# A change to a kernel

A Trainium2 kernel in raw Bass. Each change is traced through the code before it is run; then its result is given, and at the end why.

## The inputs

From the reference program:

~~~python
kernel_name = 'mk_perceiver_d2_seqx_r4_9baca3'
~~~

The reference program's inputs, by name, type and shape:

~~~text
x: float32 [1, 128, 256]
ctx_1024: float32 [1, 12544, 256]
mask_BxSxS2_bf1: bool [1, 128, 12544]
L0_xattn_Wq: float32 [256, 256]
L0_xattn_Wkv: float32 [256, 512]
L0_xattn_Wo: float32 [256, 256]
L0_attn_Wq: float32 [256, 768]
L0_attn_Wk: float32 [256, 768]
L0_attn_Wv: float32 [256, 1536]
L0_attn_Wg: float32 [256, 1536]
L0_attn_Wo: float32 [1536, 256]
L0_attn_conv_q: float32 [768, 4]
L0_attn_conv_k: float32 [768, 4]
L0_attn_conv_v: float32 [1536, 4]
L0_attn_Wgk: float32 [256, 12]
L0_attn_Wb: float32 [256, 12]
L0_attn_b_b: float32 [12]
L0_attn_A_log: float32 [12]
L0_attn_dt_bias: float32 [12]
L0_attn_g_norm_weight: float32 [128]
L0_ffn_router_w: float32 [8, 256]
L0_ffn_router_b: float32 [8]
L0_ffn_expert_w: float32 [8, 256, 256]
L0_ffn_expert_b: float32 [8, 256]
L1_xattn_Wq: float32 [256, 256]
L1_xattn_bq: float32 [256]
L1_xattn_Wk: float32 [256, 256]
L1_xattn_bk: float32 [256]
L1_xattn_Wv: float32 [256, 256]
L1_xattn_bv: float32 [256]
L1_attn_Wqkv: float32 [768, 256]
L1_attn_Wout: float32 [256, 256]
L1_attn_Wgate: float32 [256, 256]
L1_attn_bgate: float32 [256]
L1_attn_decay_param: float32 [16]
L1_ffn_Wg: float32 [256, 8]
L1_ffn_bg: float32 [8]
L1_ffn_We: float32 [8, 256, 256]
L1_ffn_be: float32 [8, 256]
~~~

## The kernel

This version passes the check below. Parts that the changes do not touch are left out, as marked.

~~~python
from contextlib import ExitStack
import concourse.bass as bass
from concourse import mybir
F32 = mybir.dt.float32
BF16 = mybir.dt.bfloat16
U8 = mybir.dt.uint8
ALU = mybir.AluOpType
ACT = mybir.ActivationFunctionType
AX = mybir.AxisListType
P = 128
D = 256
DC = D // P
M = 12544
CT = 7
CH = CT * P
# ... lines 16 to 18 left out
HCH = CH // 2
NCH = M // CH
# ... lines 21 to 26 left out
H1, D1 = 16, 16
S1 = D1 ** -0.5
# ... lines 29 to 32 left out
KROWS = NJ * D1
KONES = KROWS + 3
VW = H1 * (D1 + 1) + D1 - 1
# ... lines 36 to 39 left out
TAPS = 4
# ... lines 41 to 46 left out
def build(nc, a, out):
# ... lines 48 to 50 left out
    def S(name):
        if name not in sems:
            sems[name] = nc.alloc_semaphore(name)
        return sems[name]
    def renew(keep):
# ... lines 56 to 58 left out
        with nc.Block() as block:
            @block.gpsimd
            def _(pool):
                pool.nop()
    def some(value):
        return not (isinstance(value, int) and value <= 0)
# ... lines 65 to 69 left out
    def wcols(w, c=DC):
        return w.rearrange("(c p) n -> p c n", c=c)
    def sb(st, name, shape, dt=F32):
        return st.enter_context(nc.sbuf_tensor(name, shape, dt))
# ... lines 74 to 79 left out
    with ctx:
        psum = ctx.enter_context(nc.psum_tensor("bank", [P, 8, 512], F32))
        bank = [psum[:, i, :] for i in range(8)]
# ... lines 83 to 85 left out
        ident = sb(keep, "ident", [P, P])
# ... lines 87 to 92 left out
        half = sb(keep, "half", [P, 2])
# ... lines 94 to 112 left out
        def ln_pe(pe, tag, b):
            pe.wait_ge(S(tag + "_xn"), 1)
            for k in range(DC):
                ins = pe.transpose(bank[b][:, k * P:(k + 1) * P], xn[:, k * P:(k + 1) * P], ident[:])
            ins.then_inc(S(tag + "_xnT"), 1)
        def ln_act(act, tag, b):
            act.wait_ge(S(tag + "_xnT"), 1)
            act.copy(hT[:].rearrange("p k t -> p (k t)"), bank[b][:, 0:D]).then_inc(S(tag + "_hT"), 1)
# ... lines 121 to 132 left out
        def load_later_weights(eng, part):
            def get(dst, src):
                eng.dma_start(dst, src).then_inc(S("gw_in"), 16)
            if part == 0:
                get(Wc[:, :, 0:KB * P], wcols(a["L0_attn_Wq"]))
                get(Wc[:, :, KB * P:2 * KB * P], wcols(a["L0_attn_Wk"]))
            elif part == 1:
                get(Wc[:, :, 2 * KB * P:], wcols(a["L0_attn_Wv"]))
            elif part == 2:
                get(Wg[:], wcols(a["L0_attn_Wg"]))
            elif part == 3:
                get(Wo[:], wcols(a["L0_attn_Wo"], NH))
            elif part == 4:
                get(Wgb[:, :, 0:NH], wcols(a["L0_attn_Wgk"]))
                get(Wgb[:, :, NH:], wcols(a["L0_attn_Wb"]))
            elif part == 5:
                get(convw[:, 0:KB], wcols(a["L0_attn_conv_q"], KB))
                get(convw[:, KB:2 * KB], wcols(a["L0_attn_conv_k"], KB))
                get(convw[:, 2 * KB:], wcols(a["L0_attn_conv_v"], VB))
            elif part == 6:
                get(gbias[:, 0:NH], a["L0_attn_dt_bias"].partition_broadcast(P))
                get(gbias[:, NH:], a["L0_attn_b_b"].partition_broadcast(P))
                get(nA[:], a["L0_attn_A_log"].partition_broadcast(P))
                get(gnw[:], a["L0_attn_g_norm_weight"].partition_broadcast(P))
            elif part == 7:
                eng.dma_start(ew[:], a["L0_ffn_expert_w"].rearrange("e (c p) d -> p (e c) d", p=P)
                              ).then_inc(S("ew0_in"), 16)
        GW_LOADS = 14
        WEIGHT_PARTS = 8
        xa = ExitStack()
        Wo0 = sb(xa, "Wo0", [P, DC, D])
        run0 = sb(xa, "run0", [P, 2, H0])
        acc0 = sb(xa, "acc0", [P, H0, D0 + 1])
        o0 = sb(xa, "o0", [P, D])
        oT0 = sb(xa, "oT0", [P, DC, P])
# ... lines 168 to 179 stand in the diff
        mask0 = sb(l0, "mask0", [P, 2, CH], U8)
        pen0 = sb(l0, "pen0", [P, CH], BF16)
        gate0 = sb(l0, "gate0", [P, 2])
        sc0 = sb(l0, "sc0", [P, 2, H0, CH])
        mx0 = sb(l0, "mx0", [P, H0, 2])
        top0 = sb(l0, "top0", [P, H0])
        neg0 = sb(l0, "neg0", [P, H0])
        dm0 = sb(l0, "dm0", [P, 2, H0])
        f0 = sb(l0, "f0", [P, 2, H0])
        den0 = sb(l0, "den0", [P, 2, H0, 2])
        pT0 = sb(l0, "pT0", [P, 2, H0 * P])
        ots0 = sb(l0, "ots0", [P, H0 // 2 * P])
        v1s = sb(l0, "v1s", [P, 2, CT, VW])
        kf = sb(l0, "kf", [P, 2, HW[0]])
        kt3 = [sb(l0, f"kt3{half}", [P, 3, DC, HW[half]], BF16) for half in range(2)]
        raw1 = v0[:, 1].rearrange("p t h d -> p (t h d)")[:, 0:3 * DC * D].rearrange("p (w c d) -> p w c d", w=3, c=DC)
        kscr = [nc.dram_tensor(f"kscr{half}", (NCH, NJ, P, DC, HW[half]), BF16).ap() for half in range(2)]
# ... lines 197 to 211 stand in the diff
                pool.memset(mhalf[:], -0.5).then_inc(S("mhalf"), 1)
                pool.wait_ge(S("mhalf"), 1)
                pool.memset(ident[:], 0.0).then_inc(S("ident"), 1)
                pool.wait_ge(S("ident"), nth("ident"))
                pool.affine_select(out=ident[:], in_=ident[:], compare_op=ALU.not_equal, fill=1.0, base=0,
                                              pattern=[[-1, P]], channel_multiplier=1).then_inc(S("ident"), 1)
                pool.wait_ge(S("ident"), nth("ident"))
                ln_pool(pool, "ln0")
                pool.memset(acc0[:], 0.0).then_inc(S("acc0"), 1)
                pool.memset(run0[:], LOWEST).then_inc(S("run0_lowest"), 1)
                v = v1s[:].rearrange("p s t w -> p (s t) w")
                pool.memset(v[:, :, 0:H1 * (D1 + 1)].rearrange("p t (h d) -> p t h d", h=H1)[:, :, :, D1],
                            1.0).then_inc(S("v1_ones"), 1)
                pool.memset(v[:, :, H1 * (D1 + 1):], 0.0).then_inc(S("v1_ones"), 1)
            @block.vector
            def _(dve):
                dve.wait_ge(S("x_in"), 16)
                ln_dve(dve, "ln0")
                dve.wait_ge(S("q0_psum"), 1)
                dve.tensor_scalar(q0[:].rearrange("p b q -> p (b q)"), bank[1][:, 0:D], S0, None,
                                  ALU.mult).then_inc(S("q0"), 1)
            @block.tensor
            def _(pe):
                pe.wait_ge(S("ident"), 2)
                ln_pe(pe, "ln0", 0)
                pe.wait_ge(S("ln0_hT"), 1)
                pe.wait_ge(S("wq0_in"), 16)
                for b in range(DC):
                    for k in range(DC):
                        ins = pe.matmul(bank[1][:, b * P:(b + 1) * P], Wq0[:, k, b * P:(b + 1) * P], hT[:, k, :],
                                        start=(k == 0), stop=(k == DC - 1))
# ... lines 243 to 251 stand in the diff
        ALL0 = tuple(op for before, after in PLAN0 for op in before + after)
        PRO0 = ALL0[0:8] + ("W0",) + ALL0[8:]
        KVO = tuple(op for op in ALL0 if op[0] in "KJV")
        NKV = len(KVO)
        def kv_bank(op, s):
            return KV[(s + KVO.index(op)) % 2]
        def kv_done(op, c):
            return NKV * c + KVO.index(op) + 1
        def steps(eng, step, last):
            step(0, 0, 0)
            with eng.Fori(0, (NCH - 2) // 2) as i:
                step(i * 2 + 1, 1, i)
                step(i * 2 + 2, 0, i + 1)
            last(NCH - 1, 1, (NCH - 2) // 2)
        with nc.Block() as block:
            @block.gpsimd
            def _(pool):
                pool.tensor_copy(identb[:], ident[:]).then_inc(S("identb"), 1)
                pool.wait_ge(S("identb"), nth("identb"))
                pool.memset(onesb[:], 1.0).then_inc(S("onesb"), 1)
                pool.wait_ge(S("onesb"), nth("onesb"))
                pool.memset(tri[:], 1.0).then_inc(S("tri"), 1)
                pool.wait_ge(S("tri"), nth("tri"))
                pool.affine_select(out=tri[:], in_=tri[:], compare_op=ALU.is_ge, fill=0.0, base=0,
                                              pattern=[[1, P]], channel_multiplier=-1).then_inc(S("tri"), 1)
                pool.wait_ge(S("tri"), nth("tri"))
                pool.memset(below[:], 1.0).then_inc(S("below"), 1)
                pool.wait_ge(S("below"), nth("below"))
                pool.affine_select(out=below[:], in_=below[:], compare_op=ALU.is_gt, fill=0.0, base=0,
                                              pattern=[[-1, P]], channel_multiplier=1).then_inc(S("below"), 1)
                pool.wait_ge(S("below"), nth("below"))
                pool.memset(level[:], 0.0).then_inc(S("masks"), 1)
                pool.wait_ge(S("masks"), nth("masks"))
                for n, z in enumerate(LEVELS[:-1]):
                    v = level[:, n].rearrange("p (b u) -> p b u", u=2 * z)
                    v = v[:, :, 0:z] if n else v[:, :, z:2 * z]
                    nb = P // (2 * z)
                    first = -z if n else 0
                    pool.memset(v, 1.0 if n else -1.0).then_inc(S("masks"), 1)
                    pool.wait_ge(S("masks"), nth("masks"))
                    pool.affine_select(out=v, in_=v, compare_op=ALU.is_ge, fill=0.0, base=first,
                                                  pattern=[[-2 * z, nb], [0, z]], channel_multiplier=1).then_inc(S("masks"), 1)
                    pool.wait_ge(S("masks"), nth("masks"))
                    pool.affine_select(out=v, in_=v, compare_op=ALU.is_ge, fill=0.0, base=z - 1 - first,
                                                  pattern=[[2 * z, nb], [0, z]], channel_multiplier=-1).then_inc(S("masks"), 1)
                    pool.wait_ge(S("masks"), nth("masks"))
                pool.memset(half[:], 0.0).then_inc(S("masks"), 1)
                pool.wait_ge(S("masks"), nth("masks"))
                for e in range(2):
                    pool.memset(half[e * DK:(e + 1) * DK, e:e + 1], 1.0).then_inc(S("masks"), 1)
                    pool.wait_ge(S("masks"), nth("masks"))
                def parts(c, k):
                    half, b = k // 2, k % 2
                    kh, f = kt3[half], kf[:, k % 2, 0:HW[half]]
                    pool.wait_ge(S("kvread0"), kv_done(f"J{k}", c))
                    if b == 0:
                        if some(48 * c):
                            pool.wait_ge(S(f"kscr{half}"), 48 * c)
                    pool.tensor_copy(kh[:, 0, b], f).then_inc(S("k11"), 1)
                    pool.wait_ge(S("k11"), 4 * c + k + 1)
                    pool.tensor_tensor(kh[:, 1, b], f, kh[:, 0, b], ALU.subtract).then_inc(S("k21"), 1)
                    pool.wait_ge(S("k21"), 4 * c + k + 1)
                    pool.tensor_tensor(f, f, kh[:, 0, b], ALU.subtract).then_inc(S("kr1"), 1)
                    pool.wait_ge(S("kr1"), 4 * c + k + 1)
                    pool.tensor_tensor(kh[:, 2, b], f, kh[:, 1, b], ALU.subtract).then_inc(S("k31"), 1)
                for c in range(NCH):
                    for k in range(4):
                        parts(c, k)
            @block.sync
# ... lines 321 to 328 stand in the diff
                def store_keys(c, half):
                    sp.wait_ge(S("k31"), 4 * c + 2 * half + 2)
                    for j, n in K_RUNS:
                        sp.dma_start(kscr[half][c, j:j + n].rearrange("k p b m -> p k (b m)"),
                                     kt3[half][:, 0:n].rearrange("p k b m -> p k (b m)")).then_inc(S(f"kscr{half}"), 16)
                def store_values(c):
                    sp.wait_ge(S("kvread0"), kv_done("V6", c))
# ... lines 336 to 350 stand in the diff
                    store_keys(c, 0)
                    store_values(c)
                    store_keys(c, 1)
                    if c + 2 < NCH:
                        load(c + 2, c % 2)
                    if c < WEIGHT_PARTS:
                        load_later_weights(sp, c)
                for half in range(2):
                    sp.wait_ge(S(f"kscr{half}"), 48 * NCH)
                    sp.wait_ge(S(f"vscr_{half}"), 16 * NCH // 2)
            @block.tensor
            def _(pe):
                def kv_free(op, c):
                    i = KVO.index(op)
                    if some(NKV * c + i - 1):
# ... lines 366 to 387 stand in the diff
                            ins = pe.matmul(bank[kv_bank(op, s)][:, 0:HCH], Wk0[:, i, b * P:(b + 1) * P],
# ... lines 389 to 405 stand in the diff
                                            ctxT0[:, i, HO[half]:HO[half] + HW[half]], start=(i == 0), stop=(i == DC - 1))
                        ins.then_inc(S("kv0"), 1)
                    elif op[0] == "S":
                        if isinstance(c, int) and c == 0:
# ... lines 410 to 418 stand in the diff
                                  kT0[r, h // 2, half * HCH:(half + 1) * HCH],
# ... lines 420 to 426 stand in the diff
                                            Wv01[:, i].rearrange("p w o -> p (w o)"),
                                            start=(i == 0), stop=(i == DC - 1))
                        ins.then_inc(S("kv0"), 1)
                def turn_exps(c, s, t):
                    pe.wait_ge(S("exp0"), 8 * c + (4 if (t + 1) * P <= HCH else 8))
                    if some(CT * c + t - 1):
                        pe.wait_ge(S("pT0"), CT * c + t - 1)
                    for h in range(H0):
                        ins = pe.transpose(bank[PT[(s + t) % 2]][:, h * P:(h + 1) * P],
                                           sc0[:, s, h, t * P:(t + 1) * P], ident[:])
                    ins.then_inc(S("pt0"), 1)
                def values(c, s, t):
                    pe.wait_ge(S("pT0"), CT * c + t + 1)
                    if t == 0:
                        if some(c):
                            pe.wait_ge(S("ots0"), c)
                    pe.wait_ge(S("kvread0"), kv_done(f"V{t}", c))
                    for h in range(H0):
                        ins = pe.matmul(bank[OT][h % 2 * D0:(h % 2 + 1) * D0, h // 2 * P:(h // 2 + 1) * P],
                                        v0[:, s, t, h, :], pT0[:, (s + t) % 2, h * P:(h + 1) * P],
                                        start=(t == 0 and h < 2), stop=(t == CT - 1), skip_group_check=True)
                    ins.then_inc(S("pv0"), 1)
                def turn(c):
                    pe.wait_ge(S("ots0"), c + 1)
                    pe.wait_ge(S("acc0"), 4 * c + 1)
                    for j in range(H0 // 2):
                        ins = pe.transpose(bank[OB][:, j * P:(j + 1) * P], ots0[:, j * P:(j + 1) * P], ident[:])
                    ins.then_inc(S("ob0"), 1)
                for op in PRO0:
                    side(op, 0, 0, 0)
                def step(c, s, n, ahead=True):
                    turn_exps(c, s, 0)
                    if not (isinstance(c, int) and c == 0):
                        turn(c - 1)
                    for t in range(CT):
                        if t + 1 < CT:
                            turn_exps(c, s, t + 1)
                        for op in PLAN0[t][0] if ahead else ():
                            side(op, c + 1, 1 - s, n + s)
                        values(c, s, t)
                        for op in PLAN0[t][1] if ahead else ():
                            side(op, c + 1, 1 - s, n + s)
                steps(pe, step, lambda c, s, n: step(c, s, n, False))
                turn(NCH - 1)
            @block.vector
            def _(dve):
# ... lines 473 to 484 stand in the diff
                        if k == 0:
                            dve.wait_ge(S("pen0"), c + 1)
                            if some(CT * (c - 1)):
                                dve.wait_ge(S("pt0"), CT * (c - 1))
                        dve.memset(gate0[:, k % 2:k % 2 + 1], 0.0)
                        dve.tensor_tensor_reduce(out=sc0[:, s, h, half * HCH:(half + 1) * HCH],
                                                 in0=bank[SX[k % 2]][:, 0:HCH],
# ... lines 492 to 497 stand in the diff
                            dve.wait_ge(S("exp0"), 8 * c)
                        dve.tensor_scalar(neg0[:], run0[:, s], -1.0, None, ALU.mult).then_inc(S("neg0"), 1)
                        if some(c - 1):
                            dve.wait_ge(S("f0"), c - 1)
                        dve.tensor_tensor(dm0[:, s], run0[:, 1 - s], run0[:, s], ALU.subtract).then_inc(S("dm0"), 1)
                def read_out(c):
                    dve.wait_ge(S("pv0"), CT * (c + 1))
                    dve.wait_ge(S("acc0"), 4 * c + 1)
                    dve.tensor_copy(ots0[:], bank[OT][:, 0:H0 // 2 * P]).then_inc(S("ots0"), 1)
                def rescale(c, s):
                    dve.wait_ge(S("acc0"), 4 * c + 1)
                    dve.wait_ge(S("f0"), c + 1)
                    dve.tensor_tensor(acc0[:], acc0[:], bc(f0[:, s, :], 2, [P, H0, D0 + 1]), ALU.mult).then_inc(S("acc0"), 1)
                    for half in range(2):
                        dve.wait_ge(S("acc0"), 4 * c + 2 + half)
                        dve.tensor_tensor(acc0[:, :, D0], acc0[:, :, D0], den0[:, s, :, half],
                                          ALU.add).then_inc(S("acc0"), 1)
                    dve.wait_ge(S("ob0"), c + 1)
                    dve.tensor_tensor(acc0[:, :, 0:D0], acc0[:, :, 0:D0],
                                      bank[OB][:, 0:D].rearrange("p (h d) -> p h d", h=H0),
                                      ALU.add).then_inc(S("acc0"), 1)
                def penalty(c, s, n):
                    dve.wait_ge(S(f"mask0_{s}"), 16 * n + 16)
                    if some(8 * c):
                        dve.wait_ge(S("smread0"), 8 * c)
                    dve.tensor_scalar(pen0[:], mask0[:, s], MASKED, -MASKED, ALU.mult,
                                      ALU.add).then_inc(S("pen0"), 1)
                penalty(0, 0, 0)
                for op in PRO0:
                    side(op, 0, 0, 0)
                def step(c, s, n):
                    if not (isinstance(c, int) and c == 0):
                        read_out(c - 1)
                    for op in ALL0:
                        side(op, c + 1, 1 - s, n + s)
                        if op == "T1":
                            penalty(c + 1, 1 - s, n + s)
                        if op == "T2" and not (isinstance(c, int) and c == 0):
                            rescale(c - 1, 1 - s)
                def last(c, s, n):
                    read_out(c - 1)
                    rescale(c - 1, 1 - s)
                    read_out(c)
                    rescale(c, s)
                steps(dve, step, last)
            @block.scalar
            def _(act):
                def side(op, c, s, n):
                    k = int(op[1:])
                    if op[0] == "K":
                        half, b = k // 2, k % 2
                        act.wait_ge(S("kv0"), kv_done(op, c))
                        if some(8 * c):
                            act.wait_ge(S("sm0"), 8 * c)
                        act.copy(kT0[:, b, half * HCH:(half + 1) * HCH],
# ... lines 553 to 563 stand in the diff
                        act.wait_ge(S("kv0"), kv_done(op, c))
                        if isinstance(c, int) and c == 0 and k == 0:
                            act.wait_ge(S("b1_in"), 48)
                        if some(4 * c + k - 1):
                            act.wait_ge(S("k31"), 4 * c + k - 1)
                        act.activation(kf[:, k % 2, 0:HW[half]], bank[kv_bank(op, s)][:, 0:HW[half]], ACT.Identity,
                                       bias=b1[:, 1, b:b + 1]).then_inc(S("kvread0"), 1)
                    elif op[0] == "V":
                        act.wait_ge(S("kv0"), kv_done(op, c))
                        if some(CT * (c - 1)):
                            act.wait_ge(S("pv0"), CT * (c - 1))
                        if k == 0:
                            if isinstance(c, int) and c == 0:
                                act.wait_ge(S("v1_ones"), 2)
                            if some(16 * n):
                                act.wait_ge(S(f"vscr_{s}"), 16 * n)
                        act.copy(v0[:, s, k], bank[kv_bank(op, s)][:, 0:D].rearrange("p (h d) -> p h d", h=H0))
                        act.copy(v1s[:, s, k, 0:H1 * (D1 + 1)].rearrange("p (h d) -> p h d", h=H1)[:, :, 0:D1],
                                 bank[kv_bank(op, s)][:, D:2 * D].rearrange("p (h d) -> p h d", h=H1)
                                 ).then_inc(S("kvread0"), 1)
                    elif op[0] == "E":
                        exps(c, s, 0, k)
                    elif op[0] == "F":
                        act.wait_ge(S("dm0"), c + 1)
                        act.activation(f0[:, s, :], dm0[:, s, :], ACT.Exp).then_inc(S("f0"), 1)
                def exps(c, s, half, h):
                    cols = slice(half * HCH, (half + 1) * HCH)
                    act.wait_ge(S("neg0"), c + 1)
                    act.activation(sc0[:, s, h, cols], sc0[:, s, h, cols], ACT.Exp, bias=neg0[:, h:h + 1],
                                   accum_out=den0[:, s, h, half:half + 1]).then_inc(S("exp0"), 1)
                def take_exps(c, s, t):
                    act.wait_ge(S("pt0"), CT * c + t + 1)
                    if some(CT * c + t - 1):
                        act.wait_ge(S("pv0"), CT * c + t - 1)
                    u = (s + t) % 2
                    act.copy(pT0[:, u, :], bank[PT[u]][:]).then_inc(S("pT0"), 1)
                for op in PRO0:
                    side(op, 0, 0, 0)
                def step(c, s, n, ahead=True):
                    take_exps(c, s, 0)
                    for t in range(CT):
                        if t + 1 < CT:
# ... lines 606 to 612 left out
        l0.close()
# ... lines 614 to 649 left out
        def hb(g):
            return slice(g * GH, (g + 1) * GH)
# ... lines 652 to 657 left out
        with nc.Block() as block:
            @block.gpsimd
            def _(pool):
# ... lines 661 to 691 left out
            def _(dve):
# ... lines 693 to 751 left out
                for g in range(NG):
# ... lines 753 to 758 left out
                    dve.tensor_tensor(U[:, hb(g)], U[:, hb(g)], bc(ident[:], 1, [P, GH, P]), ALU.add).then_inc(S("U1"), 1)
# ... lines 760 to 799 left out
                    dve.tensor_tensor(oh[:, hb(g)], oh[:, hb(g)], bc(ss[:, hb(g)], 2, [P, GH, DV]), ALU.mult).then_inc(S("on"), 1)
# ... lines 801 to 813 left out
            def _(act):
                def tap(g):
                    b0, n = GROUPS[g]
                    act.wait_ge(S("cproj"), g + 1)
                    act.copy(xpad[:, b0:b0 + n, TAPS - 1:], b4(GBANK[g])[:, 0:n])
# ... lines 819 to 822 left out
                def keep_rows(g):
                    b0, n = GROUPS[g]
                    act.wait_ge(S("cproj"), g + 1)
                    act.copy(xpad[:, b0:b0 + n, TAPS - 1:], b4(GBANK[g])[:, 0:n]).then_inc(S("qcopy"), 1)
                def products(g, part):
# ... lines 828 to 832 left out
                    for j in range(2 * part, 2 * part + 2):
                        for k in range(TAPS):
                            late, w_ = TAPS - 1 - k, convw[:, b0 + j, k:k + 1]
                            if g < 4:
                                ins = act.activation(vp[:, k, g % 2, j], xpad[:, b0 + j, k:k + P], ACT.Copy, scale=w_)
                            else:
                                ins = act.activation(vp[:, k, g % 2, j, late:], bank[GBANK[g]][:, j * P:(j + 1) * P - late],
                                                     ACT.Copy, scale=w_)
# ... lines 841 to 848 left out
                def first_inverse(g):
                    act.wait_ge(S("X1_psum"), g + 1)
                    act.copy(X[:, hb(g)], b4(ZB[g])).then_inc(S("X1"), 1)
                act.wait_ge(S("o0T_psum"), 1)
                act.copy(oT0[:].rearrange("p k t -> p (k t)"), bank[7][:, 0:D]).then_inc(S("o0T"), 1)
# ... lines 854 to 887 left out
                for n in range(1, NL):
                    for g in range(NG):
                        act.wait_ge(S("XT"), NG * (n - 1) + g + 1)
                        act.copy(U[:, hb(g)], b4(XB[g])).then_inc(S("U"), 1)
# ... lines 892 to 907 left out
                for g in range(NG):
                    act.wait_ge(S("wmm"), g + 1)
                    act.copy(w[:, hb(g)], b4(XB[g])).then_inc(S("w"), 1)
                for g in range(NG):
                    act.wait_ge(S("zmm"), g + 1)
                    act.copy(Z[HALF:, hb(g)], b4(ZB[g])[HALF:]).then_inc(S("z"), 1)
# ... lines 914 to 916 left out
                for g in range(NG):
                    act.wait_ge(S("oT_psum"), g + 1)
                    act.copy(oT[:, hb(g)], b4(ZB[g])).then_inc(S("oT"), 1)
            @block.tensor
            def _(pe):
                def heads(g, b, lhs, rhs, name, transpose=False):
                    for j in range(GH):
                        h = g * GH + j
                        o = bank[b][:, j * P:(j + 1) * P]
                        ins = pe.transpose(o, lhs(h), ident[:]) if transpose else \
# ... lines 927 to 961 left out
                for k in range(DC):
                    ins = pe.transpose(bank[7][:, k * P:(k + 1) * P], o0[:, k * P:(k + 1) * P], ident[:])
# ... lines 964 to 1076 left out
        def experts(tag, router, router_rows, router_bias, expert_bias, top, last, loads=None, clears=None, turned=None):
# ... lines 1078 to 1102 left out
            with nc.Block() as block:
                @block.sync
                def _(sp):
                    if router_rows:
                        sp.dma_start(rw[:], router).then_inc(S(n("rw_in")), 16)
                    else:
                        sp.dma_start(rwT[:], wcols(router)).then_inc(S(n("rw_in")), 16)
# ... lines 1110 to 1118 left out
                def _(pool):
# ... lines 1120 to 1125 left out
                def _(pe):
                    def expert(i):
                        if i >= 2:
                            pe.wait_ge(S(n("eT")), i - 1)
                        for k in range(DC):
                            for c in range(DC):
                                ins = pe.transpose(bank[3 + i % 2][:, (k * DC + c) * P:(k * DC + c + 1) * P],
                                                   ew[:, i * DC + c, k * P:(k + 1) * P], ident[:])
# ... lines 1134 to 1140 left out
                    if router_rows:
                        for k in range(DC):
                            ins = pe.transpose(bank[1][:, k * E:(k + 1) * E], rw[:, k * P:(k + 1) * P], ident[0:E, 0:E])
# ... lines 1144 to 1159 left out
                    pe.transpose(bank[1][0:E, 0:P], wt[:], ident[:]).then_inc(S(n("wtT_psum")), 1)
# ... lines 1161 to 1164 left out
                def _(act):
                    def expert(i):
                        act.wait_ge(S(n("eT_psum")), i + 1)
                        act.copy(eT[:, :, i, :], bank[3 + i % 2][:].rearrange("p (k o) -> p k o", k=DC)
# ... lines 1169 to 1172 left out
                    if router_rows:
                        act.wait_ge(S(n("rwT_psum")), 1)
                        act.copy(rwT[:].rearrange("p k e -> p (k e)"), bank[1][:, 0:DC * E]).then_inc(S(n("rwT")), 1)
# ... lines 1176 to 1183 left out
                    act.copy(wtT[:], bank[1][0:E, 0:P]).then_inc(S(n("wtT")), 1)
                @block.vector
                def _(dve):
# ... lines 1187 to 1242 left out
        acc1 = sb(xb, "acc1", [P, H1, D1 + 1])
# ... lines 1244 to 1250 left out
        v1 = sb(l1, "v1", [P, R1, CT, VW])
# ... lines 1252 to 1264 left out
        def gather(sp, c, half):
            sp.dma_start(krows[half][0:KROWS, c % R1].rearrange("r h m -> r (h m)"),
                         kscr[half][c].rearrange("j (d h) b m -> (j d) (h b m)", d=D1)
                         ).then_inc(S(f"krows{half}_{c % R1}"), 16)
# ... lines 1269 to 1271 left out
        def l1_loads(sp):
            o = (0, 6, 8, 10)
            for k, name in enumerate(("L1_attn_Wqkv", "L1_attn_Wout", "L1_attn_Wgate")):
                sp.dma_start(lraw[:, o[k]:o[k + 1]], wcols(a[name], o[k + 1] - o[k])).then_inc(S("lraw_in"), 16)
# ... lines 1276 to 1297 left out
        UNITS = CT * H1 // GH
# ... lines 1299 to 1308 left out
        def plan1(c, t, k):
            for op in PLAN1[t][k]:
# ... lines 1311 to 1313 left out
                elif op == "M":
# ... lines 1315 to 1322 left out
        SMSEQ = PRO1 + tuple(op for c in range(NCH) for t in range(CT) for k in range(SLOTS) for op in plan1(c, t, k)) + (("R", NCH - 1, 0),)
# ... lines 1324 to 1326 left out
        def krow(h):
            return h % (P // D1) * DC + h // (P // D1)
        with nc.Block() as block:
            @block.sync
            def _(sp):
                def rows(c):
# ... lines 1333 to 1343 left out
                for j in range(NJ):
                    sp.dma_start(qrows[j * D1:(j + 1) * D1, 0],
                                 qscr[Q_TERM[j]].rearrange("(h d) q -> d h q", d=D1)).then_inc(S("qrows_in"), 16)
# ... lines 1347 to 1352 left out
                rows(0)
                gather(sp, 2, 1)
                fetch_values(sp, 2)
                for c in range(NCH):
# ... lines 1357 to 1361 left out
                    if c + 1 < NCH:
                        rows(c + 1)
# ... lines 1364 to 1369 left out
            def _(pool):
                def maximum(c):
# ... lines 1372 to 1374 left out
                    if some(c):
                        pool.wait_ge(S("mt1"), c)
                    pool.tensor_scalar(n31[:, 0, 0:H1], run1[:, s], -1.0, None, ALU.mult).then_inc(S("maxstep1"), 1)
                    if some(c - 1):
# ... lines 1379 to 1386 left out
                def rescale(c):
                    pool.wait_ge(S("acc1"), 2 * c + 1)
                    pool.wait_ge(S("f1"), c + 1)
                    pool.tensor_tensor(acc1[:], acc1[:], bc(f1[:, c % 2, :], 2, [P, H1, D1 + 1]), ALU.mult).then_inc(S("acc1"), 1)
# ... lines 1391 to 1405 left out
            def _(pe):
                def sm_free(op):
                    i = SMPOS[op] - 2
                    if i >= 0:
# ... lines 1410 to 1412 left out
                        elif kind == "M":
# ... lines 1414 to 1416 left out
                def score(c, h):
                    r, b = c % R1, sm_bank(("S", c, h))
                    if h == 0:
                        for half in range(2):
                            pe.wait_ge(S(f"krows{half}_{r}"), 16 * (c // R1 + 1))
# ... lines 1422 to 1431 left out
                def turn(c):
# ... lines 1433 to 1435 left out
                    for j in range(4):
                        ins = pe.transpose(bank[b][:, j * P:(j + 1) * P], ots1[:, j * P:(j + 1) * P], ident[:])
                    ins.then_inc(S("ob1"), 1)
                def side(kind, c, h):
                    if kind == "S":
                        score(c, h)
                    elif kind == "M":
# ... lines 1443 to 1445 left out
                def scores(c, u):
# ... lines 1447 to 1453 left out
                    if some(g - 2):
                        pe.wait_ge(S("exp1"), g - 2)
                    half = t // HT[0]
                    cols = slice((t - half * HT[0]) * P, (t - half * HT[0] + 1) * P)
# ... lines 1458 to 1462 left out
                def values(c, u):
                    t, j, g = u // 4, u % 4, UNITS * c + u
                    pe.wait_ge(S("exp1"), g + 1)
                    if u == 0:
                        if some(c):
                            pe.wait_ge(S("ots1"), c)
                        pe.wait_ge(S(f"v1_{c % R1}"), 16 * (c // R1 + 1))
                    for i in range(GH):
                        h = GH * j + i
                        ins = pe.matmul(bank[OT1][32 * i:32 * i + 32, j * P:(j + 1) * P],
                                        v1[:, c % R1, t, h * (D1 + 1):h * (D1 + 1) + 32],
                                        p1[:, g % PR, i * P:(i + 1) * P],
                                        start=(u == 0), stop=(t == CT - 1), skip_group_check=True)
# ... lines 1476 to 1484 left out
                for i, b in enumerate(LB):
                    for k in range(DC):
                        for c in range(2):
                            ins = pe.transpose(bank[b][:, (k * 2 + c) * P:(k * 2 + c + 1) * P],
                                               lraw[:, 2 * i + c, k * P:(k + 1) * P], ident[:])
# ... lines 1490 to 1496 left out
                for c in range(NCH):
                    for t in range(CT):
                        for k in range(SLOTS):
                            if k < 2:
                                for u in (4 * t + 2 * k + 4, 4 * t + 2 * k + 5):
                                    if u < UNITS:
                                        scores(c, u)
                                    elif c + 1 < NCH:
# ... lines 1505 to 1512 left out
            def _(dve):
# ... lines 1514 to 1527 left out
                def largest(c, h):
                    b = sm_bank(("S", c, h))
                    dve.wait_ge(S("sm1"), H1 * c + h + 1)
                    dve.tensor_reduce(mx1[:, c % 2, h:h + 1],
                                      psum[:, b:b + 2, :].rearrange("p b n -> p (b n)")[:, 0:CH],
                                      AX.X, ALU.max).then_inc(S("smread1"), 1)
                def read_out(c):
                    dve.wait_ge(S("pv1"), UNITS * (c + 1))
                    if some(c):
                        dve.wait_ge(S("ob1"), c)
                    dve.tensor_copy(ots1[:], bank[OT1][:]).then_inc(S("ots1"), 1)
                def running(c):
                    s = c % 2
                    dve.wait_ge(S("smread1"), H1 * (c + 1))
                    if some(c):
                        dve.wait_ge(S("dm1"), c)
                    dve.tensor_tensor(run1[:, s], run1[:, 1 - s], mx1[:, s], ALU.max).then_inc(S("run1"), 1)
                def add_values(c):
                    dve.wait_ge(S("acc1"), 2 * c + 2)
                    dve.wait_ge(S("ob1"), c + 1)
                    dve.tensor_tensor(acc1[:], acc1[:],
                                      bank[sm_bank(("R", c, 0))].rearrange("p (h d) -> p h d", h=H1)[:, :, 0:D1 + 1],
                                      ALU.add).then_inc(S("acc1"), 1)
                def side(kind, c, h):
# ... lines 1552 to 1555 left out
                    elif kind == "R":
# ... lines 1557 to 1570 left out
                for c in range(NCH):
                    if some(c):
                        read_out(c - 1)
                    for t in range(CT):
# ... lines 1575 to 1580 left out
            def _(act):
                def rows_of_maximum(c):
                    act.wait_ge(S("mt1"), c + 1)
                    act.copy(n3T1[:, c % 2, :], bankb[sm_bank(("M", c, 0))][0:3 * HP, 0:P]).then_inc(S("n3T1"), 1)
                    act.wait_ge(S("dm1"), c + 1)
                    act.activation(f1[:, c % 2, :], dm1[:, c % 2, :], ACT.Exp).then_inc(S("f1"), 1)
                def softmax(c, u):
                    g = UNITS * c + u
                    act.wait_ge(S("st1"), g + 1)
                    if some(g - PR + 1):
# ... lines 1591 to 1593 left out
                for i, b in enumerate(LB):
                    act.wait_ge(S("lT_psum"), i + 1)
                    act.copy(lT[:, :, 2 * i:2 * i + 2, :], bank[b][:].rearrange("p (k c o) -> p k c o", k=DC, c=2)
# ... lines 1597 to 1602 left out
                for c in range(NCH):
                    for t in range(CT):
                        for k in range(SLOTS):
                            if k < 2:
                                for u in (4 * t + 2 * k + 4, 4 * t + 2 * k + 5):
                                    if u < UNITS:
                                        softmax(c, u)
                                    elif c + 1 < NCH:
# ... lines 1611 to 1627 left out
        with nc.Block() as block:
            @block.gpsimd
            def _(pool):
                ln_pool(pool, "ln3")
            @block.vector
            def _(dve):
                dve.reciprocal(rd1[:], acc1[:, :, D1]).then_inc(S("lstep"), 1)
                dve.wait_ge(S("lstep"), nth("lstep"))
                o3 = o1[:].rearrange("p (h d) -> p h d", h=H1)
                dve.tensor_tensor(o3, acc1[:, :, 0:D1], bc(rd1[:], 2, [P, H1, D1]), ALU.mult).then_inc(S("lstep"), 1)
# ... lines 1638 to 1644 left out
                dve.wait_ge(S("eng"), 1)
# ... lines 1646 to 1678 left out
            def _(act):
                def expert(i):
                    act.wait_ge(S("moe1eT_psum"), i + 1)
                    act.copy(eT1[:, :, i, :], bank[EB[i % 4]][:].rearrange("p (k o) -> p k o", k=DC)).then_inc(S("moe1eT"), 1)
                ln_act(act, "ln3", 0)
                act.wait_ge(S("ng"), 1)
                act.activation(ng[:], ng[:], ACT.Exp).then_inc(S("eng"), 1)
                act.wait_ge(S("qkv_psum"), 2)
                act.copy(qkv[:, 4:6], bank[4][:, 0:D].rearrange("p (c t) -> p c t", c=2)).then_inc(S("vl"), 1)
# ... lines 1688 to 1698 left out
            def _(pe):
                def expert(i):
                    if i >= 4:
                        pe.wait_ge(S("moe1eT"), i - 3)
                    for k in range(DC):
                        for c in range(DC):
                            ins = pe.transpose(bank[EB[i % 4]][:, (k * DC + c) * P:(k * DC + c + 1) * P],
                                               ew[:, i * DC + c, k * P:(k + 1) * P], ident[:])
# ... lines 1707 to 1759 left out
~~~

## The check

Each version is built for the chip and then run in the instruction-level simulator with its race detector on. The run must end, and the outputs must be finite and agree with the reference within bounds. A version can fail by a data race, a semaphore race, a deadlock, NaN or inf, wrong values, a read of memory that it has not written, or a refusal by the build. The simulator fills memory that was never written with NaN and refuses most reads of bytes that still belong to an earlier tile.

## Change 1, to the kernel above

~~~diff
--- before.py
+++ after.py
@@ -168,12 +168,15 @@
         rd0 = sb(xa, "rd0", [P, H0])
         fl0 = sb(xa, "fl0", [P, H0])
         l0 = ExitStack()
+        SQ = 32
+        QC = D * SQ // P
+        HG = HCH // SQ
         Wq0 = sb(l0, "Wq0", [P, DC, D])
         Wk0 = sb(l0, "Wk0", [P, DC, D])
         WTk = sb(l0, "WTk", [P, DC, D])
         Wv01 = sb(l0, "Wv01", [P, DC, 2, D])
         q0 = sb(l0, "q0", [P, DC, P])
-        ctx0 = sb(l0, "ctx0", [P, 2, CT, D])
+        ctx0 = sb(l0, "ctx0", [P, 2, CH // SQ, QC])
         ctxT0 = sb(l0, "ctxT0", [P, DC, CH])
         kT0 = sb(l0, "kT0", [P, DC, CH])
         v0 = sb(l0, "v0", [P, 2, CT, H0, D0])
@@ -197,15 +200,25 @@
         vscr = nc.dram_tensor("vscr", (NCH, P, CT, VW), F32).ap()
         ctx_rows = a["ctx_1024"].rearrange("b m d -> (b m) d")
         mask_rows = a["mask_BxSxS2_bf1"].rearrange("b q m -> (b q) m")
-        def chunk_of(c):
-            return ctx_rows[bass.ds(c * CH, CH), :].rearrange("(t p) d -> p t d", p=P)
+        def load_quarters(eng, tile, m, name):
+            rows = m.rearrange("(i t) d -> t i d", t=SQ)
+            for j in range(P // SQ):
+                eng.dma_start(tile[j * SQ:(j + 1) * SQ], rows[:, :, j * QC:(j + 1) * QC]).then_inc(S(name), 16)
+        def load_context(eng, c, s):
+            for half in range(2):
+                load_quarters(eng, ctx0[:, s, half * HG:(half + 1) * HG], ctx_rows[bass.ds(c * CH + half * HCH, HCH), :], f"ctx0_{s}")
+        def input_rows(m):
+            return m.rearrange("(j k c) o -> j c k o", k=DC, c=SQ)
+        def load_permuted(sp, tile, m, name):
+            rows = input_rows(m)
+            for j in range(P // SQ):
+                sp.dma_start(tile[j * SQ:(j + 1) * SQ], rows[j]).then_inc(S(name), 16)
         with nc.Block() as block:
             @block.sync
             def _(sp):
                 sp.dma_start(xres[:], a["x"].rearrange("b q d -> (b q) d")).then_inc(S("x_in"), 16)
                 sp.dma_start(Wq0[:], wcols(a["L0_xattn_Wq"])).then_inc(S("wq0_in"), 16)
-                sp.dma_start(ctx0[:, 0], chunk_of(0)).then_inc(S("ctx0_0"), 16)
-                sp.dma_start(Wk0[:], wcols(a["L0_xattn_Wkv"][:, 0:D])).then_inc(S("wk0_in"), 16)
+                load_permuted(sp, Wk0[:], a["L0_xattn_Wkv"][:, 0:D], "wk0_in")
                 sp.dma_start(mask0[:, 0], mask_rows[:, 0:CH]).then_inc(S("mask0_0"), 16)
             @block.gpsimd
             def _(pool):
@@ -243,9 +256,9 @@
                 ins.then_inc(S("q0_psum"), 1)
             @block.scalar
             def _(act):
+                load_context(act, 0, 0)
                 ln_act(act, "ln0", 0)
         SX, KV, PT, OT, OB = (0, 3), (1, 2), (4, 5), 6, 7
-        TG = ((0, 0, 4), (1, 0, 4), (0, 4, 3), (1, 4, 3))
         PLAN0 = ((("T0", "T1"), ("T2", "T3")), (("K0", "K1"), ("K2", "K3")), (("S0", "S1"), ("J0", "S2", "S3")),
                  (("V0", "S4", "S5"), ("J1", "S6", "S7", "M0")), (("V1", "E0", "E1", "E2", "E3"), ("V2", "V3")),
                  (("J2",), ("V4", "V5")), (("V6", "F0"), ("J3",)))
@@ -321,8 +334,8 @@
             def _(sp):
                 def load(c, s):
                     if some(4 * (c - 1)):
-                        sp.wait_ge(S("xp0"), 4 * (c - 1))
-                    sp.dma_start(ctx0[:, s], chunk_of(c)).then_inc(S(f"ctx0_{s}"), 16)
+                        sp.wait_ge(S("ctxT0"), 4 * (c - 1))
+                    load_context(sp, c, s)
                     if some(c - 1):
                         sp.wait_ge(S("pen0"), c - 1)
                     sp.dma_start(mask0[:, s], mask_rows[:, bass.ds(c * CH, CH)]).then_inc(S(f"mask0_{s}"), 16)
@@ -336,15 +349,18 @@
                     sp.dma_start(vscr[c].rearrange("p t w -> p (t w)"),
                                  v1s[:, c % 2].rearrange("p t w -> p (t w)")).then_inc(S(f"vscr_{c % 2}"), 16)
                 for k, name in ((1, "L1_xattn_Wk"), (2, "L1_xattn_Wv"), (0, "L1_xattn_Wq")):
-                    sp.dma_start(raw1[:, k], wcols(a[name])).then_inc(S("raw1_in"), 16)
-                sp.dma_start(Wv01[:, :, 0, :], wcols(a["L0_xattn_Wkv"][:, D:2 * D])).then_inc(S("wv0_in"), 16)
+                    if k:
+                        load_quarters(sp, raw1[:, k].rearrange("p c (i d) -> p (c i) d", d=QC), a[name], "raw1_in")
+                    else:
+                        sp.dma_start(raw1[:, k], wcols(a[name])).then_inc(S("raw1_in"), 16)
+                load_permuted(sp, Wv01[:, :, 0, :], a["L0_xattn_Wkv"][:, D:2 * D], "wv0_in")
                 for b in range(DC):
                     sp.dma_start(b1[:, 1, b:b + 1],
                                  a["L1_xattn_bk"][b * P:(b + 1) * P].rearrange("(h d one) -> d h one", d=D1, one=1),
                                  allow_slow_non_contiguous=True).then_inc(S("b1_in"), 16)
                 sp.dma_start(b1[:, 0, :], a["L1_xattn_bq"].rearrange("(c p) -> p c", c=DC),
                              allow_slow_non_contiguous=True).then_inc(S("b1_in"), 16)
-                sp.dma_start(ctx0[:, 1], chunk_of(1)).then_inc(S("ctx0_1"), 16)
+                load_context(sp, 1, 1)
                 sp.dma_start(mask0[:, 1], mask_rows[:, CH:2 * CH]).then_inc(S("mask0_1"), 16)
                 sp.dma_start(Wo0[:], wcols(a["L0_xattn_Wo"])).then_inc(S("wo0_in"), 16)
                 for c in range(NCH):
@@ -366,22 +382,10 @@
                         pe.wait_ge(S("kvread0"), NKV * c + i - 1)
                 def side(op, c, s, n):
                     k = int(op[1:])
-                    if op[0] == "T":
-                        if k == 0:
-                            pe.wait_ge(S(f"ctx0_{s}"), 16 * n + 16)
-                            if some(8 * c):
-                                pe.wait_ge(S("smread0"), 8 * c)
-                        if k >= 2:
-                            pe.wait_ge(S("ctxT0"), 4 * c + k - 1)
-                        h, t0, nt = TG[k]
-                        for t in range(nt):
-                            ins = pe.transpose(bank[SX[k % 2]][:, t * P:(t + 1) * P], ctx0[:, s, t0 + t, h * P:(h + 1) * P],
-                                               ident[:])
-                        ins.then_inc(S("xp0"), 1)
-                    elif op[0] == "K":
+                    if op[0] == "K":
                         half, b = k // 2, k % 2
                         if isinstance(c, int) and c == 0:
-                            pe.wait_ge(S("wk0_in"), 16)
+                            pe.wait_ge(S("wk0_in"), 64)
                         pe.wait_ge(S("ctxT0"), 4 * c + 2 * half + 2)
                         kv_free(op, c)
                         for i in range(DC):
@@ -389,17 +393,16 @@
                                             ctxT0[:, i, half * HCH:(half + 1) * HCH], start=(i == 0), stop=(i == DC - 1))
                         ins.then_inc(S("kv0"), 1)
                     elif op[0] == "W":
-                        pe.wait_ge(S("raw1_in"), 48)
-                        for w_, b in ((1, OT), (2, OB), (0, PT[0])):
-                            for i in range(DC):
-                                for o in range(DC):
-                                    ins = pe.transpose(bank[b][:, (i * DC + o) * P:(i * DC + o + 1) * P],
-                                                       raw1[:, w_, o, i * P:(i + 1) * P], ident[:])
-                            ins.then_inc(S("WT1_psum"), 1)
+                        pe.wait_ge(S("raw1_in"), 144)
+                        for i in range(DC):
+                            for o in range(DC):
+                                ins = pe.transpose(bank[PT[0]][:, (i * DC + o) * P:(i * DC + o + 1) * P],
+                                                   raw1[:, 0, o, i * P:(i + 1) * P], ident[:])
+                        ins.then_inc(S("WT1_psum"), 1)
                     elif op[0] == "J":
                         half, b = k // 2, k % 2
                         if isinstance(c, int) and c == 0 and k == 0:
-                            pe.wait_ge(S("WT1"), 3)
+                            pe.wait_ge(S("WT1"), 3 * DC + 1)
                         kv_free(op, c)
                         for i in range(DC):
                             ins = pe.matmul(bank[kv_bank(op, s)][:, 0:HW[half]], WTk[:, i, b * P:(b + 1) * P],
@@ -410,9 +413,7 @@
                             pe.wait_ge(S("q0"), 1)
                         half, h = k // H0, k % H0
                         pe.wait_ge(S("kvread0"), kv_done(f"K{2 * half + h // 2}", c))
-                        if k == 0:
-                            pe.wait_ge(S("ctxT0"), 4 * c + 4)
-                        if k >= 2:
+                        if some(8 * c + k - 1):
                             pe.wait_ge(S("smread0"), 8 * c + k - 1)
                         r = slice(h % 2 * D0, (h % 2 + 1) * D0)
                         pe.matmul(bank[SX[k % 2]][:, 0:HCH], q0[r, h // 2, :],
@@ -420,7 +421,7 @@
                                   start=True, stop=True).then_inc(S("sm0"), 1)
                     elif op[0] == "V":
                         if isinstance(c, int) and c == 0 and k == 0:
-                            pe.wait_ge(S("wv0_in"), 16)
+                            pe.wait_ge(S("wv0_in"), 64)
                         kv_free(op, c)
                         for i in range(DC):
                             ins = pe.matmul(bank[kv_bank(op, s)][:], ctxT0[:, i, k * P:(k + 1) * P],
@@ -473,12 +474,13 @@
                 def side(op, c, s, n):
                     k = int(op[1:])
                     if op[0] == "T":
-                        h, t0, nt = TG[k]
-                        dve.wait_ge(S("xp0"), 4 * c + k + 1)
-                        if some(NKV * c):
+                        half, i = k // 2, k % 2
+                        dve.wait_ge(S(f"ctx0_{s}"), 128 * n + 64 * half + 64)
+                        if k == 0 and some(NKV * c):
                             dve.wait_ge(S("kv0"), NKV * c)
-                        dve.tensor_copy(ctxT0[:, h, t0 * P:(t0 + nt) * P],
-                                        bank[SX[k % 2]][:, 0:nt * P]).then_inc(S("ctxT0"), 1)
+                        groups = slice(half * HG, (half + 1) * HG)
+                        dve.transpose(ctxT0[:, i, half * HCH:(half + 1) * HCH],
+                                      ctx0[:, s, groups, i * SQ:(i + 1) * SQ]).then_inc(S("ctxT0"), 1)
                     elif op[0] == "S":
                         half, h = k // H0, k % H0
                         dve.wait_ge(S("sm0"), 8 * c + k + 1)
@@ -492,6 +494,15 @@
                                                  in1=pen0[:, half * HCH:(half + 1) * HCH], scale=1.0,
                                                  scalar=LOWEST, op0=ALU.add, op1=ALU.max,
                                                  accum_out=mx0[:, h, half:half + 1]).then_inc(S("smread0"), 1)
+                    elif op[0] == "W":
+                        dve.wait_ge(S("raw1_in"), 144)
+                        quarters = raw1.rearrange("p w c (i d) -> p w (c i) d", d=QC)
+                        for i in range(DC):
+                            for b in range(DC):
+                                dve.transpose(WTk[:, i, b * P:(b + 1) * P].rearrange("p (d h) -> p h d", d=D1),
+                                              quarters[:, 1, b * (P // SQ):(b + 1) * (P // SQ), i * SQ:(i + 1) * SQ]
+                                              ).then_inc(S("WT1"), 1)
+                            dve.transpose(Wv01[:, i, 1, :], quarters[:, 2, :, i * SQ:(i + 1) * SQ]).then_inc(S("WT1"), 1)
                     elif op[0] == "M":
                         running_maximum(dve, "0", c, s, mx0, top0, run0, 8, 2)
                         if some(8 * c):
@@ -553,11 +564,6 @@
                                  bank[kv_bank(op, s)][:, 0:HCH]).then_inc(S("kvread0"), 1)
                     elif op[0] == "W":
                         act.wait_ge(S("WT1_psum"), 1)
-                        act.copy(WTk[:].rearrange("p k (b d h) -> p (k b) h d", b=DC, d=D1),
-                                 bank[OT].rearrange("p (kb h d) -> p kb h d", kb=DC * DC, d=D1)).then_inc(S("WT1"), 1)
-                        act.wait_ge(S("WT1_psum"), 2)
-                        act.copy(Wv01[:, :, 1, :], bank[OB].rearrange("p (k o) -> p k o", k=DC)).then_inc(S("WT1"), 1)
-                        act.wait_ge(S("WT1_psum"), 3)
                         act.copy(WTq[:].rearrange("p k o -> p (k o)"), bank[PT[0]]).then_inc(S("WT1"), 1)
                     elif op[0] == "J":
                         half, b = k // 2, k % 2
~~~

### Trace

1. Hunks in order.
- Constants: SQ=32, QC=256*32/128=64, HG=448/32=14. ctx0 becomes [P,2,28,64], as many bytes as [P,2,7,256].
- Helpers: `load_quarters` (4 DMAs, 16 each), `load_context` (two of those on `ctx0_{s}`), `load_permuted` (4 DMAs). Wk0 is loaded permuted.
- Block 1: chunk 0's context load moves to the scalar queue. TG goes.
- Sync: `load` waits on ctxT0 instead of xp0. raw1 slots 1 and 2 are loaded in quarters, Wv01 permuted, chunk 1 through `load_context`.
- Tensor: T branch removed. W transposes only slot 0 into bank 4. Thresholds become wk0_in 64, raw1_in 144, WT1 3*DC+1, wv0_in 64. The S waits change.
- Vector: T becomes a transpose from ctx0 to ctxT0. A new W branch writes WTk and Wv01.
- Scalar: W keeps only the WTq copy.

2. Do the context layout and the weights agree? `rows = m.rearrange("(i t) d -> t i d", t=SQ)` on [448,256] gives [32,14,256]. Quarter j takes columns j*64..j*64+63, shape [32,14,64], which equals `tile[j*32:(j+1)*32]`. So partition 32j+t, group g, column u holds ctx[32g+t, 64j+u]. The Vector transpose works in 32x32 blocks, as the Trainium skill's VectorE page states. For i it writes ctxT0[32j+c, i, 32g+t] = ctx[32g+t, 64j+32i+c]. `input_rows` puts W row 64j+32k+c at partition 32j+c, slot k. The contraction indices match for Wk0 and for Wv01 slot 0.

3. L1 weights. The old PE transposes gave WT[q, i, row] = W[row, 128i+q]. Now raw1[32j+t, g, u] = W[32g+t, 64j+u], with g from 0 to 7. The transpose for i gives row 32g+t at partition 32j+c for input 64j+32i+c, the same permutation as ctxT0. For WTk, input groups 4b..4b+3 stream 128 rows in order h*16+d, and the output view "(d h) -> p h d" walks h then d, storing at d*8+h as the old copy did. Wv01[:, i, 1, :] takes 256 plain columns. The values are right. WTq keeps its unpermuted load and PE path.

4. Are the operands legal? The transposes read and write fp32 in SBUF on all 128 partitions. Sizes match: 14*32=448, 4*32=128, 8*32=256. The shapes differ in rank ([P,448] against [P,14,32]). Whether the builder objects is not in the printed lines, and the Trainium skill does not say; nothing printed refuses it.

5. Weight semaphores. raw1_in: 64+64+16=144, so both waits need the full total. wk0_in and wv0_in: 4*16=64 each, also full. WT1: Vector gives 2*(2+1)=6 and Scalar 1, total 7 = 3*2+1, again full. J0 waits for 7 before it uses WTk; V0 comes later on the same queue and so is covered for Wv01. Bank 4 is next used by `turn_exps`, after J0, hence after the WTq copy.

6. raw1 lies in v0[:,1]. Could Scalar's V copy of chunk 1 overwrite it while Vector transposes? That copy waits for kv0 of chunk 1, issued by PE after J0's WT1>=7. Closed.

7. Does ctxT0 reuse hold? T0 of chunk c waits kv0>=15c (NKV=4+4+7=15), so all readers of chunk c-1 are done; T1..T3 follow in Vector's FIFO. PE K waits ctxT0>=4c+2half+2, and J and V come after K3's 4c+4. For c=0: 2, then 4.

8. Score banks. S k of chunk c waits smread0>=8c+k-1, the completion of the S two earlier in the same bank. c=0: S2 waits 1; c=1: S0 waits 7, S1 waits 8. The removed T waits on smread0 and ctxT0 guarded banks 0 and 3 against transposes that no longer exist. No cycle appears between PE and Vector here, since of PE's work Vector's T of c+1 waits only for chunk c's kv, issued in the previous PE step.

9. Context slot reuse. `load(c, s)` waits ctxT0>=4*(c-1), all T reads of chunks 0..c-2. c=2: 4, chunk 0 is read. c=13: 48, chunks 0..11. No overwrite, and the earlier load on that semaphore has been fully counted by T2's wait.

10. Now the T wait itself: `dve.wait_ge(S(f"ctx0_{s}"), 128 * n + 64 * half + 64)`. Who can raise ctx0_s? `load_context` issues half 0's four DMAs, then half 1's four, all with `.then_inc(S(name), 16)` on the same semaphore and with no wait between them. Chunk 0: T0 waits 64, while eight DMAs worth 128 may be in flight. Is 64 reachable without all of half 0? Each DMA is 32 partitions over 16 SDMA engines. If eight engines finish their shares of all eight DMAs, they post 8*8=64, while the other eight engines have posted nothing. The Trainium skill's DMA page states exactly this: completion is not FIFO per issuing queue, and two DMAs in flight sharing one semaphore can meet an intermediate wait early.

11. Does something else order it? For chunk 0 the load is in the previous block. No printed line waits for 128 before T0; the block end shows no DMA wait, and the code keeps its own waits in the second block for block 1's loads. For chunk 1, the load is issued in this very block, and T0(1) waits 64 with nothing more. Middle trip, chunk 6 (n=3): wait 448, with base 384 and all eight new DMAs issued together up to 512; same ambiguity. Last chunk 13 (n=6): wait 832 of 896, same. T2's wait (128n+128) is a full total and sound.

12. Step 10 thus gives a wait that increments of half 1 can meet in place of half 0's, and behind it a possible read of ctx0 groups 0..13 before they have landed. The old code had one DMA per slot semaphore, and every other multi-DMA wait printed in these hunks asks for the whole total.

13. Weighing. Layouts, counts, bank reuse and aliasing close. The one open fault is the half-0 threshold on ctx0_s, present from the first chunk. It is a property of the semaphore's increments, so a detector that follows the DMA completion rule should report it at T0 whatever the timing, ahead of the data race behind it. If the detector takes one queue's DMAs as completing in order, the version would pass. The forecast is a semaphore race.

Verdict before the run: it fails with a semaphore race (chance of passing: 27 in 100).

### Result

The version failed with a semaphore race.

~~~text
SemaphoreRace: DVE (I-1838) waits for semaphore $117 ctx0_0 >= 64, which can be met by Activation (I-104) (incremented it to 16), Activation (I-105) (incremented it to 32), Activation (I-106) (incremented it to 48), Activation (I-107) (incremented it to 64) and also by Activation (I-108) (incremented it to 80), Activation (I-109) (incremented it to 96), Activation (I-110) (incremented it to 112), Activation (I-111) (incremented it to 128): on hardware the wait may pass after either.
~~~

## Trying a fix

Step 10 found this fault: DVE's first wait on ctx0_0 is the half-0 value 64, which Activation's half-0 loads (to 64) and half-1 loads (to 128) can both meet. ctx0_1 has the same slip. Each half needs its own semaphore; waiting for 128 would lose the half-by-half start.

~~~diff
--- before.py
+++ after.py
@@ -207,5 +207,5 @@
         def load_context(eng, c, s):
             for half in range(2):
-                load_quarters(eng, ctx0[:, s, half * HG:(half + 1) * HG], ctx_rows[bass.ds(c * CH + half * HCH, HCH), :], f"ctx0_{s}")
+                load_quarters(eng, ctx0[:, s, half * HG:(half + 1) * HG], ctx_rows[bass.ds(c * CH + half * HCH, HCH), :], f"ctx0_{s}_{half}")
         def input_rows(m):
             return m.rearrange("(j k c) o -> j c k o", k=DC, c=SQ)
@@ -476,5 +476,5 @@
                     if op[0] == "T":
                         half, i = k // 2, k % 2
-                        dve.wait_ge(S(f"ctx0_{s}"), 128 * n + 64 * half + 64)
+                        dve.wait_ge(S(f"ctx0_{s}_{half}"), 64 * n + 64)
                         if k == 0 and some(NKV * c):
                             dve.wait_ge(S("kv0"), NKV * c)
~~~

Each semaphore now gains 64 per load of its slot, and the wait asks for 64 * n + 64, the full total. The next load of that slot follows `ctxT0` >= 4 * (c - 1), hence after both halves were awaited, so later increments cannot stand in. Two more semaphores are used, which should fit in the 256 on the core, of which some are reserved. A left-out line naming the old semaphores, or a fault hidden behind this one in the transposes or weights, remains possible; passing is likelier. Chance of passing: 79 in 100.

The patched version passed the check.

The run confirms that, with a semaphore per half, the wait for `64 * n + 64` no longer races, and that no second fault showed in the check; the patched version was not run on a chip. The patch cures the fault. It keeps the start on half 0 before half 1 has landed and gives up no overlap; its cost is two more semaphore names. A semaphore per half is one cure and not the only one: holding the half-1 loads back until half 0's increments are counted would also make the wait sound, but the two halves would then no longer be in flight together.

## Why change 1 failed

A wait on a DMA semaphore is sound when it asks for the total of all the loads that can be in flight on it. The Trainium skill's DMA page gives the ground: the SDMA engines finish independently, and two DMAs sharing one semaphore can fill each other's count. Before the change each slot's load was one DMA, and the wait for `16 * n + 16` was its full total. By the same page, a chip could transpose context rows that have not landed (not run).

The trace in hindsight. Step 10 decided it, with the 64 against 128 and the eight-engine count; step 11's 448 of 512 and 832 of 896 recount correctly. Step 11's "with nothing more" for chunk 1 leaves out the wait for `kv0` >= 15 that T0 makes next; that wait counts matmuls of chunk 0 and orders none of the context loads, so the conclusion stands. The result settles step 13's doubt: the checker does not take DMAs of one queue as completing in order. The patched version keeps the Vector transposes of differing rank, so step 4's open question about the builder closes as accepted. Its pass also agrees with the permuted layouts of steps 2 and 3. The possible early read of `ctx0`, named in step 12, is absent from the patched version, whose waits ask for full totals.

To carry over. When one DMA load is split into several on one semaphore, check that each wait asks for the total of everything that can be in flight on it; a wait for the first part alone needs its own semaphore, or the later part's increments must be ordered after that wait or after the increments that it counts.
